# A change to a kernel

A Trainium2 kernel in raw Bass. Each change is traced through the code before it is run; then its result is given, and at the end why.

## The inputs

The reference program's inputs, by name, type and shape:

~~~text
x: float32 [4, 256, 256]
itok_BxS_13_99985: int32 [4, 256]
ctx_2048: float32 [4, 256, 256]
mask_1xSxS2_ff0: float32 [1, 256, 256]
L0_ffn_w1: float32 [1024, 256]
L0_ffn_w2: float32 [256, 1024]
L1_xattn_Wq: float32 [256, 2048]
L1_xattn_bq: float32 [2048]
L1_xattn_Wk: float32 [256, 512]
L1_xattn_bk: float32 [512]
L1_xattn_Wv: float32 [256, 512]
L1_xattn_bv: float32 [512]
L1_xattn_Wo: float32 [2048, 256]
L1_xattn_qn_w: float32 [128]
L1_xattn_kn_w: float32 [128]
L1_ffn_gate_w: float32 [256, 32]
L1_ffn_wg: float32 [32, 256, 96]
L1_ffn_wu: float32 [32, 256, 96]
L1_ffn_wd: float32 [32, 96, 256]
L1_ffn_sg: float32 [256, 192]
L1_ffn_su: float32 [256, 192]
L1_ffn_sd: float32 [192, 256]
~~~

## The kernel

This version passes the check below. Parts that the changes do not touch are left out, as marked.

~~~python
from contextlib import ExitStack
import concourse.bass as bass
from concourse import mybir
F32 = mybir.dt.float32
F32R = mybir.dt.float32r
BF16 = mybir.dt.bfloat16
I32 = mybir.dt.int32
ALU = mybir.AluOpType
ACT = mybir.ActivationFunctionType
AX = mybir.AxisListType
P = 128
MAGIC = 12582912.0
def build_program(nc, x, itok, ctx_in, mask_in, w1, w2, Wq, bq, Wk, bk, Wv, bv, Wo, qn_w, kn_w,
                  gate_w, wg, wu, wd, sg, su, sd, out):
    B, S, D = x.shape
    T = B * S
    NT = T // P
    ND = D // P
    NE0 = ctx_in.shape[0]
    SPAN = 12500 // NE0
    FF = w1.shape[0]
    NF = FF // P
    HD = qn_w.shape[0]
    NKV = Wk.shape[1] // HD
    NH = Wq.shape[1] // HD
    G = NH // NKV
    NE, _, FE = wg.shape
    FS = sg.shape[1]
    TOPK = 6
    HALF = T // 2
    NHALF = 2
    LN_EPS, Q_EPS, RMS_EPS = 1e-5, 1e-5, 1e-6
    with ExitStack() as ctx:
        stacks = [ctx]
        def sb(name, shape, dt=F32):
            return stacks[-1].enter_context(nc.sbuf_tensor(name, shape, dt))
        def sem(name):
            return ctx.enter_context(nc.semaphore(name))
# ... lines 39 to 44 left out
        ident = sb("ident", [P, P])
        identb = sb("identb", [P, P], BF16)
# ... lines 47 to 62 left out
        ps = ctx.enter_context(nc.psum_tensor("ps", [P, 8, 512], F32))
        psb = ps[:, :, :].rearrange("p a b -> p (a b)").bitcast(BF16).rearrange("p (a b) -> p a b", a=8)
        wq_r = sb("wq_r", [P, ND, G * HD])
        wkv_r = sb("wkv_r", [P, ND, 2 * HD])
        wo_r = sb("wo_r", [P, G, D])
        wq_h = sb("wq_h", [P, ND, G * HD], F32R)
        wq_l = sb("wq_l", [P, ND, G * HD], F32R)
        wkv_h = sb("wkv_h", [P, ND, 2 * HD], F32R)
        wkv_l = sb("wkv_l", [P, ND, 2 * HD], F32R)
        wo_h = sb("wo_h", [P, G, D], F32R)
        wo_l = sb("wo_l", [P, G, D], F32R)
# ... lines 74 to 124 left out
        HS = len(h_slots)
        H_LAG = 2
        H_LEAD = 4
# ... lines 128 to 135 left out
        EG = 4
        GF = EG * FE
        JT = GF // P
        NG = NE // EG
        M_LAG = 3
        WSS_BANK = 2
        WEIGHT_UNITS = (4, 6, 7, 9, 11, 12, 14)
        WSS_UNIT = 5
        sel = sb("sel", [3 * NE, NE * FE], BF16)
        cT = sb("cT", [3 * NE, T], BF16)
        wg_r = sb("wg_r", [P, ND, GF])
        wu_r = sb("wu_r", [P, ND, GF])
        wd_r = sb("wd_r", [P, JT, D])
        wg_h = sb("wg_h", [P, 2, ND, GF], F32R)
        wg_l = sb("wg_l", [P, 2, ND, GF], F32R)
        wu_h = sb("wu_h", [P, 2, ND, GF], F32R)
# ... lines 152 to 154 left out
        e_s = sb("e_s", [P, 2, HALF])
        e_h, e_l = (c[:, :, :].rearrange("p a b -> p (a b)")[:, 0:3 * HALF].rearrange("p (a b) -> p a b", a=3)
                    for c in (ctxT_h, ctxT_l))
        NS = 2
        FSH = FS // NS
        sgu_r = sb("sgu_r", [P, 2, ND, FS])
        sd_r = sb("sd_r", [FSH, NS, D])
        sgu_h, sgu_l = (w[:, 1, :, :].rearrange("p a b -> p (a b)").rearrange("p (m d f) -> p m d f", m=2, d=ND)
                        for w in (wg_h, wg_l))
        sd_h, sd_l = (w[0:FSH, 1, 0:NS, :] for w in (wd_h, wd_l))
        gs = sb("gs", [P, NT, NE + 2])
        grep = sb("grep", [P, NT, NE + 2])
        gtop = sb("gtop", [P, NT, 8])
        gsum = sb("gsum", [P, NT])
        grec = sb("grec", [P, NT])
        gc = sb("gc", [P, NT, NE])
        gparts = sb("gparts", [P, NT, 3, NE], BF16)
        yT = xn[:, :, :].rearrange("p a b -> p (a b)").rearrange("p (d t) -> p d t", d=ND)
        load = {n: sem("ld_" + n) for n in ("x0", "x1", "ctx0", "ctx1", "itok", "w1", "w2", "small", "bkv", "knq", "mask", "gate",
                                            "wq", "wkv", "wo", "moe", "shared")}
        consts_made = sem("consts_made")
        pool_step = sem("pool_step")
        dve_step = sem("dve_step")
        act_step = sem("act_step")
        stat_ready = sem("stat_ready")
        rstd_ready = sem("rstd_ready")
# ... lines 181 to 212 left out
        x2_ready = sem("x2_ready")
# ... lines 214 to 247 left out
        y_done = sem("y_done")
        y_added = sem("y_added")
        wo_used = sem("wo_used")
        gw_split = sem("gw_split")
        shared_split = sem("shared_split")
        moe_split = sem("moe_split")
        sel_made = sem("sel_made")
        sel_copied = sem("sel_copied")
        gate_ps = sem("gate_ps")
        gate_sig = sem("gate_sig")
        parts_ready = sem("parts_ready")
        cT_ps = sem("cT_ps")
        cT_ready = sem("cT_ready")
        eg_ps = sem("eg_ps")
        eu_ps = sem("eu_ps")
        ec_ps = sem("ec_ps")
        e_silu = sem("e_silu")
        e_mult = sem("e_mult")
        e_comb = sem("e_comb")
        e_hi = sem("e_hi")
        e_lo = sem("e_lo")
        e_down = sem("e_down")
# ... lines 270 to 281 left out
        w_round = sem("w_round")
        pool_waits = sem("pool_waits")
        act_waits = sem("act_waits")
        NPAIR = NT // 2
        XT_BANKS = ((0, 1, 2, 3), (0, 2, 3, 4), (1, 1, 1, 3))
        CTX_UNITS = NHALF * ND
        SEL_CHUNKS = 4
        def three(pe, dst, wh, wl, vh, vl, start, stop, **kw):
            pe.matmul(dst, wh, vh, start=start, stop=False, **kw)
            pe.matmul(dst, wh, vl, start=False, stop=False, **kw)
            return pe.matmul(dst, wl, vh, start=False, stop=stop, **kw)
        block = ctx.enter_context(nc.Block())
        LAG_Q, LAG_S, LAG_MAX, LAG_EXP, LAG_T, LAG_PV, LAG_WO = 1, 2, 3, 4, 5, 6, 7
        NSTEP = B * G
        FIRST = LAG_WO
        UPG = JT * NHALF
        UNITS = 2 * UPG
        LAG_DOWN = 2
        def added_batch(k):
            j = k - LAG_WO
            return j // G if j >= 0 and j % G == G - 1 else None
        KV_LEAD = 5
        WO_LATE = (7,)
        KV_SPLIT = 10
        Q_SPLIT = (14, 15, 17, 18)
        WO_EARLY = (20, 21, 22)
        GATE_STEPS = [LAG_S + NSTEP, LAG_S + NSTEP + 1, LAG_WO + NSTEP - 1]
        def kv_batch(k):
            return (k + KV_LEAD) // G if (k + KV_LEAD) % G == 0 else None
        @block.sync
        def _(sp):
# ... lines 313 to 317 left out
            for n in range(NHALF):
                sp.dma_start(ctx_sb[:, n * NT // 2:(n + 1) * NT // 2, :],
                             ctx_v[:, n * NT // 2:(n + 1) * NT // 2, :]).then_inc(load[f"ctx{n}"], 16)
            sp.dma_start(itok_sb[:, :], itok.rearrange("b s -> (b s)").unsqueeze(0).broadcast_to([P, T])).then_inc(load["itok"], 16)
            sp.dma_start(w1_sb[:, :, :], w1.rearrange("(t p) d -> p t d", p=P)).then_inc(load["w1"], 16)
            sp.dma_start(w2_sb[:, :, :], w2.rearrange("(t p) d -> p t d", p=P)).then_inc(load["w2"], 16)
            sp.dma_start(smalls[0:NH, :], bq.rearrange("(h d) -> h d", d=HD)).then_inc(load["small"], 16)
            sp.dma_start(smalls[NH:NH + 1, :], qn_w.unsqueeze(0)).then_inc(load["small"], 16)
            sp.dma_start(smalls[NH + 1:NH + 2, :], kn_w.unsqueeze(0)).then_inc(load["small"], 16)
            sp.dma_start(bkv[:, 0, :], bk.unsqueeze(0).broadcast_to([P, NKV * HD])).then_inc(load["bkv"], 16)
            sp.dma_start(bkv[:, 1, :], bv.unsqueeze(0).broadcast_to([P, NKV * HD])).then_inc(load["bkv"], 16)
            sp.dma_start(qnb, qn_w.unsqueeze(0).broadcast_to([P, HD])).then_inc(load["knq"], 16)
            sp.dma_start(knq[:, :], kn_w.unsqueeze(0).broadcast_to([P, HD])).then_inc(load["knq"], 16)
            sp.dma_start(mask_sb[:, :, :], mask_in[0].rearrange("(t p) k -> p t k", p=P)).then_inc(load["mask"], 16)
            sp.dma_start(gw_r[:, :, :], gate_w.rearrange("(t p) e -> p t e", p=P)).then_inc(load["gate"], 16)
            def load_heads(kv, after):
                if after:
                    sp.wait_ge(kv_split, kv)
                sp.dma_start(wkv_r[:, :, 0:HD], Wk.rearrange("(t p) n -> p t n", p=P)[:, :, bass.ds(kv * HD, HD)]).then_inc(load["wkv"], 16)
                sp.dma_start(wkv_r[:, :, HD:2 * HD], Wv.rearrange("(t p) n -> p t n", p=P)[:, :, bass.ds(kv * HD, HD)]).then_inc(load["wkv"], 16)
                if after:
                    sp.wait_ge(wq_split, kv * G)
                sp.dma_start(wq_r[:, :, :], Wq.rearrange("(t p) n -> p t n", p=P)[:, :, bass.ds(kv * G * HD, G * HD)]).then_inc(load["wq"], 16)
                if after:
                    sp.wait_ge(wo_split, kv * G)
                sp.dma_start(wo_r[:, :, :], Wo.rearrange("(h p) n -> p h n", p=P)[:, bass.ds(kv * G, G), :]).then_inc(load["wo"], 16)
            load_heads(0, False)
            sp.wait_ge(x2_ready, NT)
            for n, w in enumerate((sg, su)):
                sp.dma_start(sgu_r[:, n, :, :], w.rearrange("(t p) f -> p t f", p=P)).then_inc(load["shared"], 16)
            sp.dma_start(sd_r[:, :, :], sd.rearrange("(t p) d -> p t d", p=FSH)).then_inc(load["shared"], 16)
            wd_v = wd.rearrange("e f d -> (e f) d").rearrange("(j p) d -> p j d", p=P)
            def load_experts(g):
                for t in range(ND):
                    sp.dma_start(wg_r[:, t, :].rearrange("p (e f) -> p e f", f=FE),
                                 wg[bass.ds(g * EG, EG), t * P:(t + 1) * P, :].rearrange("e p f -> p e f")).then_inc(load["moe"], 16)
                    sp.dma_start(wu_r[:, t, :].rearrange("p (e f) -> p e f", f=FE),
                                 wu[bass.ds(g * EG, EG), t * P:(t + 1) * P, :].rearrange("e p f -> p e f")).then_inc(load["moe"], 16)
                sp.dma_start(wd_r[:, :, :], wd_v[:, bass.ds(g * JT, JT), :]).then_inc(load["moe"], 16)
            load_experts(0)
            with sp.Fori(1, NKV) as kv:
                load_heads(kv, True)
            sp.wait_ge(sel_made, SEL_CHUNKS)
            for part in range(1, 3):
                sp.dma_start(sel[part * NE:(part + 1) * NE, :], sel[0:NE, :]).then_inc(sel_copied, 16)
            with sp.Fori(1, NG) as g:
                sp.wait_ge(moe_split, g * 6)
                load_experts(g)
            out_v = out.rearrange("b (t p) d -> p (b t) d", p=P)
            for n in range(NT // 2):
                sp.wait_ge(out_ready, n + 1)
                sp.dma_start(out_v[:, 2 * n:2 * n + 2, :], x_sb[:, 2 * n:2 * n + 2, :]).then_inc(stored, 16)
            sp.wait_ge(stored, 16 * (NT // 2))
        def wait_alone(eng, semaphore, value, passed):
            eng.wait_ge(semaphore, value)
            if not isinstance(value, int):
                eng.sem_inc(passed, 1)
        def run_attention(eng, body):
            for k in range(FIRST):
                body(0, k, False)
            with eng.Fori(0, NKV - 1) as i:
                for k in range(FIRST, FIRST + NSTEP):
                    body(i, k, False)
            for k in range(FIRST, FIRST + NSTEP):
                body(NKV - 1, k, True)
        def run_experts(eng, body):
            for k in range(LAG_DOWN):
                body(0, k, False)
            with eng.Fori(0, NG // 2 - 1) as i:
                for k in range(LAG_DOWN, LAG_DOWN + UNITS):
                    body(i, k, False)
            for k in range(LAG_DOWN, LAG_DOWN + UNITS):
                body(NG // 2 - 1, k, True)
        @block.gpsimd
        def _(pool):
            step = [0]
            def link(ins):
                step[0] += 1
                ins.then_inc(pool_step, 1)
                pool.wait_ge(pool_step, step[0])
# ... lines 398 to 406 left out
            def norm_scale(n, c):
                pool.wait_ge(stat_ready, n * NPAIR + c + 1)
                pool.tensor_tensor(rstd[:, 2 * c:2 * c + 2], veps[:, 2 * c:2 * c + 2], neg_half[:, 0:2],
                                   ALU.pow).then_inc(rstd_ready, 1)
            def split(h, l, r, done):
                step[0] += 1
                pool.tensor_copy(h, r).then_inc(pool_step, 1)
                pool.wait_ge(pool_step, step[0])
                pool.tensor_tensor(l, r, h.bitcast(F32), ALU.subtract).then_inc(done, 1)
# ... lines 416 to 468 left out
            def split_in_loop(h, l, r, done, value):
                pool.tensor_copy(h, r).then_inc(chain, 1)
                pool.wait_ge(chain, value)
                pool.tensor_tensor(l, r, h.bitcast(F32), ALU.subtract).then_inc(done, 1)
            def attention(i, k, last):
                def live(j):
                    return j >= 0 and not (last and j >= NSTEP)
# ... lines 476 to 492 left out
                if b is not None and not (last and b >= B):
# ... lines 494 to 497 left out
                    pool.tensor_tensor(v_l[:, b % B, :, :], kv_sb[:, :, HD:2 * HD], v_h[:, b % B, :, :].bitcast(F32),
                                       ALU.subtract).then_inc(v_split, 1)
                if k in WO_LATE:
                    h = len(WO_EARLY) + WO_LATE.index(k)
                    if h == len(WO_EARLY):
                        wait_alone(pool, load["wo"], 16 * i + 16, pool_waits)
                        wait_alone(pool, y_added, B * i + 1, pool_waits)
                    split_in_loop(wo_h[:, h, :], wo_l[:, h, :], wo_r[:, h, :], wo_split, 9 * i + 1 + WO_LATE.index(k))
                if last:
                    if k > WO_LATE[-1]:
                        expert_preparations(k - WO_LATE[-1] - 1)
                    return
                if k < FIRST:
                    return
                if k == KV_SPLIT:
                    wait_alone(pool, load["wkv"], 32 * i + 64, pool_waits)
                    wait_alone(pool, kv_ps, B * i + B, pool_waits)
                    split_in_loop(wkv_h[:, :, :], wkv_l[:, :, :], wkv_r[:, :, :], kv_split, 9 * i + len(WO_LATE) + 1)
                if k in Q_SPLIT:
                    h = Q_SPLIT.index(k)
                    if h == 0:
                        wait_alone(pool, load["wq"], 16 * i + 32, pool_waits)
                    wait_alone(pool, q_ps, NSTEP * i + NSTEP - G + h + 1, pool_waits)
                    split_in_loop(wq_h[:, :, h * HD:(h + 1) * HD], wq_l[:, :, h * HD:(h + 1) * HD],
                                  wq_r[:, :, h * HD:(h + 1) * HD], wq_split, 9 * i + len(WO_LATE) + 2 + h)
                if k in WO_EARLY:
                    h = WO_EARLY.index(k)
                    if h == 0:
                        wait_alone(pool, load["wo"], 16 * i + 32, pool_waits)
                    wait_alone(pool, wo_used, NSTEP * i + NSTEP - G + h + 1, pool_waits)
                    split_in_loop(wo_h[:, h, :], wo_l[:, h, :], wo_r[:, h, :], wo_split, 9 * i + len(WO_LATE) + 2 + G + h)
            def expert_preparations(n):
                if n < SEL_CHUNKS:
                    w = NE * FE // SEL_CHUNKS
                    part = sel[0:NE, n * w:(n + 1) * w]
                    if n == 0:
                        pool.wait_ge(x2_ready, NT)
                    link(pool.memset(part, 1.0))
                    link(pool.affine_select(out=part, in_=part, compare_op=ALU.is_ge, fill=0.0, base=n * w,
                                            pattern=[[1, w]], channel_multiplier=-FE))
                    pool.affine_select(out=part, in_=part, compare_op=ALU.is_ge, fill=0.0, base=FE - 1 - n * w,
                                       pattern=[[-1, w]], channel_multiplier=FE).then_inc(sel_made, 1)
                elif n < SEL_CHUNKS + 2:
                    m = n - SEL_CHUNKS
                    if m == 0:
                        pool.wait_ge(load["shared"], 48)
                    split(sgu_h[:, m, :, :], sgu_l[:, m, :, :], sgu_r[:, m, :, :], shared_split)
                elif n == SEL_CHUNKS + 2:
                    split(sd_h[:, :, :], sd_l[:, :, :], sd_r[:, :, :], shared_split)
                elif n < SEL_CHUNKS + 9:
                    if n == SEL_CHUNKS + 3:
                        pool.wait_ge(load["moe"], 16 * (2 * ND + 1))
                    split_group_part(0, 0, n - SEL_CHUNKS - 3)
            def split_group_part(g, slot, n):
                if n < 2 * ND:
                    w, t = (wg_h, wg_l, wg_r) if n < ND else (wu_h, wu_l, wu_r), n % ND
                    h, l, r = w[0][:, slot, t, :], w[1][:, slot, t, :], w[2][:, t, :]
                else:
                    part = slice(0, 2) if n == 2 * ND else slice(2, JT)
                    h, l, r = wd_h[:, slot, part, :], wd_l[:, slot, part, :], wd_r[:, part, :]
                pool.tensor_copy(h, r).then_inc(moe_chain, 1)
                pool.wait_ge(moe_chain, g * 6 + n + 1)
                pool.tensor_tensor(l, r, h.bitcast(F32), ALU.subtract).then_inc(moe_split, 1)
            norm_scale(2, 1)
            attention(0, 1 - KV_LEAD, False)
            attention(0, 2 - KV_LEAD, False)
            for c in range(2, NPAIR):
                norm_scale(2, c)
            run_attention(pool, attention)
            norm_scale(3, NPAIR - 1)
            def split_group(g, slot):
                wait_alone(pool, load["moe"], (g + 1) * 16 * (2 * ND + 1), pool_waits)
                wait_alone(pool, e_down, (g - 1) * UPG + NS * NHALF, pool_waits)
                for n in range(6):
                    split_group_part(g, slot, n)
            split_group(1, 1)
            with pool.Fori(1, NG // 2) as i:
# ... lines 575 to 577 left out
        def _(pe):
            def norm_transposes(m, c):
                pe.wait_ge(xn_ready, m * NPAIR + c + 1)
                for d in range(ND):
                    for t in range(2):
                        last = pe.transpose(ps[:, XT_BANKS[m][c], (2 * d + t) * P:(2 * d + t + 1) * P],
                                            xn[:, 2 * c + t, d * P:(d + 1) * P], ident[:, :])
                last.then_inc(xT_ps, 1)
# ... lines 586 to 647 left out
            def quantised_transposes(c):
                pe.wait_ge(xq_ready, c + 1)
                for d in range(ND):
                    for t in range(2):
                        last = pe.transpose(psb[:, 4 + c, (2 * d + t) * P:(2 * d + t + 1) * P],
                                            xq[:, 2 * c + t, d * P:(d + 1) * P], identb[:, :])
                last.then_inc(xqT_ps, 1)
            def ffn_up(t):
                pe.wait_ge(xqT_ready, t // 2 + 1)
                if t >= 2:
                    pe.wait_ge(h_ready, t - 1)
                for h in range(2):
                    for d in range(ND):
                        last = pe.matmul(ps[:, 2 * (t % 2) + h, :], xqT[:, d, t * P:(t + 1) * P],
                                         w1T[:, d, h * 512:(h + 1) * 512], start=(d == 0), stop=(d == ND - 1))
                last.then_inc(h_ps, 1)
            def ffn_transpose(t):
                pe.wait_ge(hq_ready, t + 1)
                if t >= 2:
                    pe.wait_ge(hT_ready, t - 1)
                for f in range(NF):
                    last = pe.transpose(psb[:, 4 + t % 2, f * P:(f + 1) * P], h_q[:, t % 2, f * P:(f + 1) * P], identb[:, :])
                last.then_inc(hT_ps, 1)
            def ffn_down(t):
                pe.wait_ge(hT_ready, t + 1)
                if t >= 2:
                    pe.wait_ge(x2_ready, t - 1)
                for f in range(NF):
                    last = pe.matmul(ps[:, 6 + t % 2, 0:D], hT[:, t % 2, f, :], w2T[:, f, :], start=(f == 0), stop=(f == NF - 1))
                last.then_inc(y_ps, 1)
            def attention(i, k, last_turn):
                g = NSTEP * i
                def live(j):
                    return j >= 0 and not (last_turn and j >= NSTEP)
# ... lines 682 to 777 left out
            def gate(c):
                pe.wait_ge(xT_lo, 2 * NPAIR + c + 1)
                if c == 0:
                    pe.wait_ge(gw_split, 1)
                    pe.wait_ge(s_scaled, NSTEP * NKV - 1)
                for t in range(2 * c, 2 * c + 2):
                    for d in range(ND):
                        last = three(pe, ps[:, 2, t * NE:(t + 1) * NE], xT_h[:, d, t * P:(t + 1) * P],
                                     xT_l[:, d, t * P:(t + 1) * P], gw_h[:, d, :], gw_l[:, d, :], d == 0, d == ND - 1)
                last.then_inc(gate_ps, 1)
# ... lines 788 to 811 left out
            def shared_up(u):
                f, n = u // NHALF, u % NHALF
                tok = slice(n * HALF, (n + 1) * HALF)
                if u == 0:
                    pe.wait_ge(xT_lo, 2 * NPAIR + 3)
                if u == 1:
                    pe.wait_ge(gate_sig, 1)
                if u >= 2:
                    pe.wait_ge(e_comb, u - 1)
                for m, done in ((0, eg_ps), (1, eu_ps)):
                    for d in range(ND):
                        last = three(pe, ps[0:FSH, 2 * (u % 2) + m, :], sgu_h[:, m, d, f * FSH:(f + 1) * FSH],
                                     sgu_l[:, m, d, f * FSH:(f + 1) * FSH], xT_h[:, d, tok], xT_l[:, d, tok], d == 0, d == ND - 1)
                    last.then_inc(done, 1)
            def shared_down(u):
                f, n = u // NHALF, u % NHALF
                pe.wait_ge(e_lo, u + 1)
                for d in range(ND):
                    last = three(pe, ps[:, 4 + ND * n + d, :], sd_h[:, f, d * P:(d + 1) * P], sd_l[:, f, d * P:(d + 1) * P],
                                 e_h[0:FSH, u % 3, :], e_l[0:FSH, u % 3, :], f == 0, False, skip_group_check=True)
                last.then_inc(e_down, 1)
            pe.wait_ge(shared_split, 3)
            SU = NS * NHALF
            shared_up(0)
            norm_transposes(2, NPAIR - 1)
            gate(NPAIR - 1)
            for u in range(1, SU):
                shared_up(u)
                if u >= 2:
                    shared_down(u - 2)
            shared_down(SU - 2)
            pe.wait_ge(parts_ready, 1)
            pe.wait_ge(e_comb, SU)
            for t in range(NT):
                last = pe.transpose(psb[0:3 * NE, 2, t * P:(t + 1) * P],
                                    gparts[:, t, :, :].rearrange("p a e -> p (a e)"), identb[:, :])
            last.then_inc(cT_ps, 1)
            shared_down(SU - 1)
            pe.wait_ge(sel_copied, 32)
            def experts(i, k, last_turn):
                u0 = UNITS * i + SU
                if not (last_turn and k >= UNITS):
                    slot, f, n = k // UPG % 2, k % UPG // NHALF, k % NHALF
                    tok = slice(n * HALF, (n + 1) * HALF)
                    if k % UPG == 0:
                        pe.wait_ge(moe_split, 6 * (2 * i + k // UPG + 1))
                    pe.wait_ge(e_comb, u0 + k - 1)
                    for m, wh, wl, done in ((0, wg_h, wg_l, eg_ps), (1, wu_h, wu_l, eu_ps)):
                        for d in range(ND):
                            last = three(pe, ps[:, 2 * (k % 2) + m, :], wh[:, slot, d, f * P:(f + 1) * P],
                                         wl[:, slot, d, f * P:(f + 1) * P], xT_h[:, d, tok], xT_l[:, d, tok],
                                         d == 0, d == ND - 1)
                        last.then_inc(done, 1)
                    pe.wait_ge(e_silu, u0 + k + 1)
                    if k == 0:
                        pe.wait_ge(cT_ready, 1)
                    col = (2 * i + k // UPG) * GF + f * P
                    pe.matmul(ps[:, 2 * (k % 2), :], sel[:, bass.ds(col, P)], cT[:, tok], start=True, stop=True).then_inc(ec_ps, 1)
                j = k - LAG_DOWN
                if j >= 0:
                    slot, f, n = j // UPG % 2, j % UPG // NHALF, j % NHALF
                    pe.wait_ge(e_lo, u0 + j + 1)
                    for d in range(ND):
                        last = three(pe, ps[:, 4 + ND * n + d, :], wd_h[:, slot, f, d * P:(d + 1) * P],
                                     wd_l[:, slot, f, d * P:(d + 1) * P], e_h[:, j % 3, :], e_l[:, j % 3, :],
                                     False, last_turn and j >= UNITS - NHALF, skip_group_check=True)
                    last.then_inc(e_down, 1)
# ... lines 879 to 887 left out
        def _(act):
            act.wait_ge(consts_made, 1)
            act.activation(k_ss[:, :], neg_half[:, :], ACT.Silu)
            def norm_high(m, c):
                act.wait_ge(xT_ps, m * NPAIR + c + 1)
                act.activation(xT_h[:, :, 2 * c * P:2 * (c + 1) * P],
                               ps[:, XT_BANKS[m][c], :].rearrange("p (d t) -> p d t", d=ND), ACT.Copy).then_inc(xT_hi, 1)
# ... lines 895 to 901 left out
            def m_high(u):
                act.wait_ge(masked, u + 1)
                if u >= 3:
                    act.wait_ge(down_done, u - 2)
                act.activation(m_h[:, u % 3, :], m_t[:, u % 2, :], ACT.Copy).then_inc(m_hi, 1)
# ... lines 907 to 931 left out
            def quantised(c):
                act.wait_ge(x_rounded, c + 1)
                act.activation(xq[:, 2 * c:2 * c + 2, :], xn[:, 2 * c:2 * c + 2, :], ACT.Identity,
                               bias=neg_magic[:, 0:1]).then_inc(x_integers, 1)
            def quantised_copy(c):
                act.wait_ge(xqT_ps, c + 1)
                act.activation(xqT[:, :, 2 * c * P:2 * (c + 1) * P],
                               psb[:, 4 + c, 0:2 * ND * P].rearrange("p (d t) -> p d t", d=ND), ACT.Copy).then_inc(xqT_ready, 1)
            def hidden(t):
                act.wait_ge(h_ps, t + 1)
                if t % 2 == 0:
                    act.wait_ge(act_scale_ready, t // 2 + 1)
                if t >= HS:
                    act.wait_ge(h_integers, t - HS + 1)
                act.activation(h_slots[t % HS], ps[:, 2 * (t % 2):2 * (t % 2) + 2, :].rearrange("p a b -> p (a b)"),
                               ACT.Gelu, scale=adeq[:, t:t + 1]).then_inc(h_ready, 1)
            def hT_copy(t):
                act.wait_ge(hT_ps, t + 1)
                if t >= 2:
                    act.wait_ge(y_ps, t - 1)
                act.activation(hT[:, t % 2, :, :].rearrange("p a b -> p (a b)"), psb[:, 4 + t % 2, :], ACT.Copy).then_inc(hT_ready, 1)
            def attention(i, k, last_turn):
                g = NSTEP * i
                def live(j):
                    return j >= 0 and not (last_turn and j >= NSTEP)
# ... lines 957 to 1012 left out
            act.wait_ge(gate_ps, NPAIR)
            act.activation(gs[:, :, 0:NE], ps[:, 2, 0:NT * NE].rearrange("p (t e) -> p t e", e=NE), ACT.Sigmoid).then_inc(gate_sig, 1)
            SU = NS * NHALF
            for u in range(SU + 1):
                if u < SU:
                    act.wait_ge(eg_ps, u + 1)
                    if u >= 2:
                        act.wait_ge(e_lo, u - 1)
                    act.activation(e_s[0:FSH, u % 2, :], ps[0:FSH, 2 * (u % 2), :], ACT.Silu).then_inc(e_silu, 1)
                if u >= 1:
                    j = u - 1
                    act.wait_ge(e_comb, j + 1)
                    if j >= 3:
                        act.wait_ge(e_down, j - 2)
                    act.activation(e_h[0:FSH, j % 3, :], e_s[0:FSH, j % 2, :], ACT.Copy).then_inc(e_hi, 1)
            act.wait_ge(cT_ps, 1)
            act.activation(cT[:, :], psb[0:3 * NE, 2, :], ACT.Copy).then_inc(cT_ready, 1)
            def experts(i, k, last_turn):
                u0 = UNITS * i + SU
                j = k - 1
                if j >= 0 and not (last_turn and j >= UNITS):
                    act.wait_ge(e_comb, u0 + j + 1)
                    act.wait_ge(e_down, u0 + j - 2)
                    act.activation(e_h[:, j % 3, :], e_s[:, j % 2, :], ACT.Copy).then_inc(e_hi, 1)
                if not (last_turn and k >= UNITS):
                    act.wait_ge(eg_ps, u0 + k + 1)
                    act.wait_ge(e_lo, u0 + k - 1)
                    act.activation(e_s[:, k % 2, :], ps[:, 2 * (k % 2), :], ACT.Silu).then_inc(e_silu, 1)
            run_experts(act, experts)
            for n in range(NHALF):
                act.wait_ge(e_down, NG * UPG + SU - 1 + n)
                for d in range(ND):
                    act.activation(yT[:, d, n * HALF:(n + 1) * HALF], ps[:, 4 + ND * n + d, :], ACT.Copy).then_inc(yT_ready, 1)
        @block.vector
        def _(dve):
            step = [0]
            def mark(ins):
                step[0] += 1
                ins.then_inc(dve_step, 1)
                return step[0]
            def after(n):
                dve.wait_ge(dve_step, n)
            def link(ins):
                after(mark(ins))
            def stats(t):
                return dve.bn_stats(stat6[:, t, :], x_sb[:, t, :])
            def mean_variance(t):
                return dve.bn_aggr(mv[:, t, :], stat6[:, t, :])
            def variance_eps(c):
                dve.tensor_scalar(veps[:, 2 * c:2 * c + 2], mv[:, 2 * c:2 * c + 2, 1], LN_EPS, None, ALU.add).then_inc(stat_ready, 1)
            def pair_stats(c):
                stats(2 * c)
                link(stats(2 * c + 1))
                mean_variance(2 * c)
                link(mean_variance(2 * c + 1))
                variance_eps(c)
            def norm(n, c):
                dve.wait_ge(rstd_ready, n * NPAIR + c + 1)
                for t in range(2 * c, 2 * c + 2):
                    last = dve.tensor_scalar(xn[:, t, :], x_sb[:, t, :], mv[:, t, 0:1], rstd[:, t:t + 1],
                                             ALU.subtract, ALU.mult)
                return last
            def last_added(b):
                dve.wait_ge(y_added, B * (NKV - 1) + b + 2)
                pair_stats(b)
            def norm_low(m, c):
                dve.wait_ge(xT_hi, m * NPAIR + c + 1)
                tok = slice(2 * c * P, 2 * (c + 1) * P)
                dve.tensor_tensor(xT_l[:, :, tok], ps[:, XT_BANKS[m][c], :].rearrange("p (d t) -> p d t", d=ND),
                                  xT_h[:, :, tok].bitcast(F32), ALU.subtract).then_inc(xT_lo, 1)
# ... lines 1083 to 1088 left out
            def expert_mask(e):
                if e == 0:
                    dve.wait_ge(load["itok"], 16)
                    ins = dve.tensor_scalar(emask[:, e, :], itok_sb[:, :], float(SPAN), None, ALU.is_lt)
                elif e == NE0 - 1:
                    ins = dve.tensor_scalar(emask[:, e, :], itok_sb[:, :], float(SPAN * e), None, ALU.is_ge)
                else:
                    dve.wait_ge(emask_made, e)
                    link(dve.tensor_scalar(above, itok_sb[:, :], float(SPAN * (e + 1)), None, ALU.is_ge))
                    ins = dve.scalar_tensor_tensor(out=emask[:, e, :], in0=itok_sb[:, :], scalar=float(SPAN * e),
                                                   in1=above, op0=ALU.is_ge, op1=ALU.subtract)
                ins.then_inc(emask_made, 1)
            def ctx_low(c):
                n, d = c // ND, c % ND
                tok = slice(n * HALF, (n + 1) * HALF)
                dve.wait_ge(ctxT_hi, c + 1)
                dve.tensor_tensor(ctxT_l[:, d, tok], ps[:, 4 + c, :], ctxT_h[:, d, tok].bitcast(F32),
                                  ALU.subtract).then_inc(ctxT_lo, 1)
# ... lines 1107 to 1134 left out
            def gate_unit(u):
                dve.wait_ge(silu_done, u + 1)
                if u >= 2:
                    dve.wait_ge(m_lo, u - 1)
                dve.tensor_tensor(m_t[:, u % 2, :], m_s[:, u % 2, :], ps[:, u % 4, :], ALU.mult).then_inc(gated, 1)
            def low_unit(u):
                dve.wait_ge(m_hi, u + 1)
                dve.tensor_tensor(m_l[:, u % 3, :], m_t[:, u % 2, :], m_h[:, u % 3, :].bitcast(F32),
                                  ALU.subtract).then_inc(m_lo, 1)
# ... lines 1144 to 1198 left out
                def live(j):
                    return j >= 0 and not (last_turn and j >= NSTEP)
# ... lines 1201 to 1335 left out
            def combine_weights(n):
                if n == 0:
                    dve.wait_ge(gate_sig, 1)
                    for t in range(NT):
                        last = dve.max(gtop[:, t, :], gs[:, t, 0:NE])
                    link(last)
                    link(dve.tensor_reduce(gsum[:, :], gtop[:, :, 0:TOPK], AX.X, ALU.add))
                    link(dve.memset(gtop[:, :, TOPK:8], -1.0))
                elif n == 1:
                    for t in range(NT):
                        last = dve.match_replace(out=grep[:, t, :], in_to_replace=gtop[:, t, :], in_values=gs[:, t, :],
                                                 imm_value=0.0)
                    link(dve.tensor_scalar(gsum[:, :], gsum[:, :], 1e-20, None, ALU.add))
                    link(dve.reciprocal(grec[:, :], gsum[:, :]))
                    link(dve.tensor_tensor(gc[:, :, :], gs[:, :, 0:NE], grep[:, :, 0:NE], ALU.subtract))
                    link(dve.tensor_tensor(gc[:, :, :], gc[:, :, :], grec[:, :].unsqueeze(2).broadcast_to([P, NT, NE]), ALU.mult))
                else:
                    for part in range(3):
                        last = dve.tensor_copy(gparts[:, :, part, :], gc[:, :, :])
                        if part < 2:
                            link(last)
                            link(dve.tensor_tensor(gc[:, :, :], gc[:, :, :], gparts[:, :, part, :], ALU.subtract))
                    last.then_inc(parts_ready, 1)
            SU = NS * NHALF
            for u in range(SU + 1):
                if u >= 1:
                    j = u - 1
                    dve.wait_ge(e_hi, j + 1)
                    dve.tensor_tensor(e_l[0:FSH, j % 3, :], e_s[0:FSH, j % 2, :], e_h[0:FSH, j % 3, :].bitcast(F32),
                                      ALU.subtract).then_inc(e_lo, 1)
                if u < SU:
                    dve.wait_ge(e_silu, u + 1)
                    dve.wait_ge(eu_ps, u + 1)
                    dve.tensor_tensor(e_s[0:FSH, u % 2, :], e_s[0:FSH, u % 2, :], ps[0:FSH, 2 * (u % 2) + 1, :],
                                      ALU.mult).then_inc(e_comb, 1)
                if u < 3:
                    combine_weights(u)
            def experts(i, k, last_turn):
                u0 = UNITS * i + SU
                j = k - 1
                if j >= 0 and not (last_turn and j >= UNITS):
                    dve.wait_ge(e_hi, u0 + j + 1)
                    dve.tensor_tensor(e_l[:, j % 3, :], e_s[:, j % 2, :], e_h[:, j % 3, :].bitcast(F32), ALU.subtract).then_inc(e_lo, 1)
                if not (last_turn and k >= UNITS):
                    dve.wait_ge(e_silu, u0 + k + 1)
                    dve.wait_ge(eu_ps, u0 + k + 1)
                    dve.tensor_tensor(e_s[:, k % 2, :], e_s[:, k % 2, :], ps[:, 2 * (k % 2) + 1, :], ALU.mult).then_inc(e_mult, 1)
                    dve.wait_ge(e_mult, UNITS * i + k + 1)
                    dve.wait_ge(ec_ps, UNITS * i + k + 1)
                    dve.tensor_tensor(e_s[:, k % 2, :], e_s[:, k % 2, :], ps[:, 2 * (k % 2), :], ALU.mult).then_inc(e_comb, 1)
            run_experts(dve, experts)
            for n in range(NT // 2):
                dve.wait_ge(yb_ps, n + 1)
                xb = x_sb[:, 2 * n:2 * n + 2, :].rearrange("p a b -> p (a b)")
                dve.tensor_tensor(xb, xb, ps[:, n, :], ALU.add).then_inc(out_ready, 1)
_INS = ['x', 'itok_BxS_13_99985', 'ctx_2048', 'mask_1xSxS2_ff0', 'L0_ffn_w1', 'L0_ffn_w2', 'L1_xattn_Wq', 'L1_xattn_bq',
        'L1_xattn_Wk', 'L1_xattn_bk', 'L1_xattn_Wv', 'L1_xattn_bv', 'L1_xattn_Wo', 'L1_xattn_qn_w', 'L1_xattn_kn_w',
        'L1_ffn_gate_w', 'L1_ffn_wg', 'L1_ffn_wu', 'L1_ffn_wd', 'L1_ffn_sg', 'L1_ffn_su', 'L1_ffn_sd']
_OUTS = [((4, 256, 256), 'float32')]
def kernel(**inputs):
# ... lines 1396 to 1401 left out
    for name in _INS:
        a = _np.ascontiguousarray(inputs[name])
        arrays[f"in_{name}_dram"] = a
        args.append(nc.dram_tensor(f"in_{name}_dram", a.shape, _mybir.dt.from_np(a.dtype), kind="ExternalInput").ap())
    for i, (shape, dtype) in enumerate(_OUTS):
        dt = _mybir.dt.from_np(_np.dtype(dtype))
        args.append(nc.dram_tensor(f"out_{i}_dram", shape, dt, kind="ExternalOutput").ap())
# ... lines 1409 to 1412 left out
~~~

## The check

Each version is built for the chip and then run in the instruction-level simulator with its race detector on. The run must end, and the outputs must be finite and agree with the reference within bounds. A version can fail by a data race, a semaphore race, a deadlock, NaN or inf, wrong values, a read of memory that it has not written, or a refusal by the build. The simulator fills memory that was never written with NaN and refuses most reads of bytes that still belong to an earlier tile. The race detector takes semaphore waits and drains, with what follows from them, as order. Queue order serves between TensorE's matmuls and transposes, except in the row-tile case below; on another engine it does not order a compute instruction's write after an earlier compute instruction's read, whatever the distance. It also counts as data races, when nothing orders them, two engines on one PSUM bank and 32-partition quadrant, reads included; two matmuls from different row tiles of one tiling mode into one bank and quadrant; and two Pool instructions in which different Q7 cores both read or both write the same 16 partitions, the cores being counted from each operand's start partition. A wait on an engine's compute instruction covers its earlier compute instructions. Most reads of SBUF or PSUM bytes last written under another tensor's name are refused, padding included.

## Change 1, to the kernel above

~~~diff
--- before.py
+++ after.py
@@ -141,8 +141,10 @@
         WSS_BANK = 2
         WEIGHT_UNITS = (4, 6, 7, 9, 11, 12, 14)
         WSS_UNIT = 5
-        sel = sb("sel", [3 * NE, NE * FE], BF16)
-        cT = sb("cT", [3 * NE, T], BF16)
+        cT = sb("cT", [NE, T])
+        c_dram = nc.dram_tensor("combine_weights", [NE, T], F32, kind="Internal").ap()
+        comb = [[w[:, :, :].bitcast(F32).rearrange("p a b -> p (a b)") for w in ws]
+                for ws in ((wq_h, wq_l, wo_h), (wo_l, wq_r, wo_r))]
         wg_r = sb("wg_r", [P, ND, GF])
         wu_r = sb("wu_r", [P, ND, GF])
         wd_r = sb("wd_r", [P, JT, D])
@@ -168,10 +170,9 @@
         gsum = sb("gsum", [P, NT])
         grec = sb("grec", [P, NT])
         gc = sb("gc", [P, NT, NE])
-        gparts = sb("gparts", [P, NT, 3, NE], BF16)
         yT = xn[:, :, :].rearrange("p a b -> p (a b)").rearrange("p (d t) -> p d t", d=ND)
         load = {n: sem("ld_" + n) for n in ("x0", "x1", "ctx0", "ctx1", "itok", "w1", "w2", "small", "bkv", "knq", "mask", "gate",
-                                            "wq", "wkv", "wo", "moe", "shared")}
+                                            "wq", "wkv", "wo", "moe", "shared", "comb0", "comb1")}
         consts_made = sem("consts_made")
         pool_step = sem("pool_step")
         dve_step = sem("dve_step")
@@ -251,16 +252,14 @@
         gw_split = sem("gw_split")
         shared_split = sem("shared_split")
         moe_split = sem("moe_split")
-        sel_made = sem("sel_made")
-        sel_copied = sem("sel_copied")
+        c_stored = sem("combine_weights_stored")
         gate_ps = sem("gate_ps")
         gate_sig = sem("gate_sig")
-        parts_ready = sem("parts_ready")
+        c_ready = sem("combine_weights_ready")
         cT_ps = sem("cT_ps")
         cT_ready = sem("cT_ready")
         eg_ps = sem("eg_ps")
         eu_ps = sem("eu_ps")
-        ec_ps = sem("ec_ps")
         e_silu = sem("e_silu")
         e_mult = sem("e_mult")
         e_comb = sem("e_comb")
@@ -285,7 +284,6 @@
         NPAIR = NT // 2
         XT_BANKS = ((0, 1, 2, 3), (0, 2, 3, 4), (1, 1, 1, 3))
         CTX_UNITS = NHALF * ND
-        SEL_CHUNKS = 4
         def three(pe, dst, wh, wl, vh, vl, start, stop, **kw):
             pe.matmul(dst, wh, vh, start=start, stop=False, **kw)
             pe.matmul(dst, wh, vl, start=False, stop=False, **kw)
@@ -297,12 +295,14 @@
         UPG = JT * NHALF
         UNITS = 2 * UPG
         LAG_DOWN = 2
+        COMB_DMAS = JT + EG - 1
         def added_batch(k):
             j = k - LAG_WO
             return j // G if j >= 0 and j % G == G - 1 else None
         KV_LEAD = 5
         WO_LATE = (7,)
         KV_SPLIT = 10
+        PREPARE = (9, 10, 12, 13, 14, 15)
         Q_SPLIT = (14, 15, 17, 18)
         WO_EARLY = (20, 21, 22)
         GATE_STEPS = [LAG_S + NSTEP, LAG_S + NSTEP + 1, LAG_WO + NSTEP - 1]
@@ -357,12 +357,26 @@
             load_experts(0)
             with sp.Fori(1, NKV) as kv:
                 load_heads(kv, True)
-            sp.wait_ge(sel_made, SEL_CHUNKS)
-            for part in range(1, 3):
-                sp.dma_start(sel[part * NE:(part + 1) * NE, :], sel[0:NE, :]).then_inc(sel_copied, 16)
-            with sp.Fori(1, NG) as g:
-                sp.wait_ge(moe_split, g * 6)
-                load_experts(g)
+            def load_combine(g, slot):
+                for j in range(JT):
+                    for e in range(EG):
+                        lo, hi = max(j * P, e * FE), min((j + 1) * P, (e + 1) * FE)
+                        if lo < hi:
+                            sp.dma_start(comb[slot][j][lo - j * P:hi - j * P, :],
+                                         c_dram[bass.ds(g * EG + e, 1), :].broadcast_to([hi - lo, T])).then_inc(load[f"comb{slot}"], 16)
+            sp.wait_ge(moe_split, 6)
+            load_experts(1)
+            sp.wait_ge(cT_ready, 1)
+            sp.dma_start(c_dram[:, :], cT[:, :]).then_inc(c_stored, 16)
+            sp.wait_ge(c_stored, 16)
+            for g in range(2):
+                load_combine(g, g)
+            with sp.Fori(1, NG // 2) as i:
+                for slot in range(2):
+                    sp.wait_ge(moe_split, 6 * (2 * i + slot))
+                    load_experts(2 * i + slot)
+                    sp.wait_ge(e_comb, NS * NHALF + (2 * i + slot - 1) * UPG)
+                    load_combine(2 * i + slot, slot)
             out_v = out.rearrange("b (t p) d -> p (b t) d", p=P)
             for n in range(NT // 2):
                 sp.wait_ge(out_ready, n + 1)
@@ -504,8 +518,8 @@
                         wait_alone(pool, y_added, B * i + 1, pool_waits)
                     split_in_loop(wo_h[:, h, :], wo_l[:, h, :], wo_r[:, h, :], wo_split, 9 * i + 1 + WO_LATE.index(k))
                 if last:
-                    if k > WO_LATE[-1]:
-                        expert_preparations(k - WO_LATE[-1] - 1)
+                    if k in PREPARE:
+                        expert_preparations(PREPARE.index(k))
                     return
                 if k < FIRST:
                     return
@@ -527,27 +541,16 @@
                     wait_alone(pool, wo_used, NSTEP * i + NSTEP - G + h + 1, pool_waits)
                     split_in_loop(wo_h[:, h, :], wo_l[:, h, :], wo_r[:, h, :], wo_split, 9 * i + len(WO_LATE) + 2 + G + h)
             def expert_preparations(n):
-                if n < SEL_CHUNKS:
-                    w = NE * FE // SEL_CHUNKS
-                    part = sel[0:NE, n * w:(n + 1) * w]
+                if n < 2:
                     if n == 0:
-                        pool.wait_ge(x2_ready, NT)
-                    link(pool.memset(part, 1.0))
-                    link(pool.affine_select(out=part, in_=part, compare_op=ALU.is_ge, fill=0.0, base=n * w,
-                                            pattern=[[1, w]], channel_multiplier=-FE))
-                    pool.affine_select(out=part, in_=part, compare_op=ALU.is_ge, fill=0.0, base=FE - 1 - n * w,
-                                       pattern=[[-1, w]], channel_multiplier=FE).then_inc(sel_made, 1)
-                elif n < SEL_CHUNKS + 2:
-                    m = n - SEL_CHUNKS
-                    if m == 0:
                         pool.wait_ge(load["shared"], 48)
-                    split(sgu_h[:, m, :, :], sgu_l[:, m, :, :], sgu_r[:, m, :, :], shared_split)
-                elif n == SEL_CHUNKS + 2:
+                    split(sgu_h[:, n, :, :], sgu_l[:, n, :, :], sgu_r[:, n, :, :], shared_split)
+                elif n == 2:
                     split(sd_h[:, :, :], sd_l[:, :, :], sd_r[:, :, :], shared_split)
-                elif n < SEL_CHUNKS + 9:
-                    if n == SEL_CHUNKS + 3:
+                else:
+                    if n == 3:
                         pool.wait_ge(load["moe"], 16 * (2 * ND + 1))
-                    split_group_part(0, 0, n - SEL_CHUNKS - 3)
+                    split_group_part(0, 0, n - 3)
             def split_group_part(g, slot, n):
                 if n < 2 * ND:
                     w, t = (wg_h, wg_l, wg_r) if n < ND else (wu_h, wu_l, wu_r), n % ND
@@ -565,6 +568,8 @@
                 norm_scale(2, c)
             run_attention(pool, attention)
             norm_scale(3, NPAIR - 1)
+            for n in range(len(PREPARE), 3 + 6):
+                expert_preparations(n)
             def split_group(g, slot):
                 wait_alone(pool, load["moe"], (g + 1) * 16 * (2 * ND + 1), pool_waits)
                 wait_alone(pool, e_down, (g - 1) * UPG + NS * NHALF, pool_waits)
@@ -835,19 +840,19 @@
             shared_up(0)
             norm_transposes(2, NPAIR - 1)
             gate(NPAIR - 1)
-            for u in range(1, SU):
-                shared_up(u)
-                if u >= 2:
-                    shared_down(u - 2)
-            shared_down(SU - 2)
-            pe.wait_ge(parts_ready, 1)
-            pe.wait_ge(e_comb, SU)
+            shared_up(1)
+            shared_up(2)
+            shared_down(0)
+            shared_up(3)
+            pe.wait_ge(c_ready, 1)
             for t in range(NT):
-                last = pe.transpose(psb[0:3 * NE, 2, t * P:(t + 1) * P],
-                                    gparts[:, t, :, :].rearrange("p a e -> p (a e)"), identb[:, :])
+                last = pe.transpose(ps[0:NE, 6 + t // (NT // 2), t % (NT // 2) * P:(t % (NT // 2) + 1) * P],
+                                    gc[:, t, :], ident[:, :])
             last.then_inc(cT_ps, 1)
-            shared_down(SU - 1)
-            pe.wait_ge(sel_copied, 32)
+            shared_down(2)
+            pe.wait_ge(cT_ready, 1)
+            shared_down(1)
+            shared_down(3)
             def experts(i, k, last_turn):
                 u0 = UNITS * i + SU
                 if not (last_turn and k >= UNITS):
@@ -862,11 +867,6 @@
                                          wl[:, slot, d, f * P:(f + 1) * P], xT_h[:, d, tok], xT_l[:, d, tok],
                                          d == 0, d == ND - 1)
                         last.then_inc(done, 1)
-                    pe.wait_ge(e_silu, u0 + k + 1)
-                    if k == 0:
-                        pe.wait_ge(cT_ready, 1)
-                    col = (2 * i + k // UPG) * GF + f * P
-                    pe.matmul(ps[:, 2 * (k % 2), :], sel[:, bass.ds(col, P)], cT[:, tok], start=True, stop=True).then_inc(ec_ps, 1)
                 j = k - LAG_DOWN
                 if j >= 0:
                     slot, f, n = j // UPG % 2, j % UPG // NHALF, j % NHALF
@@ -1025,8 +1025,9 @@
                     if j >= 3:
                         act.wait_ge(e_down, j - 2)
                     act.activation(e_h[0:FSH, j % 3, :], e_s[0:FSH, j % 2, :], ACT.Copy).then_inc(e_hi, 1)
-            act.wait_ge(cT_ps, 1)
-            act.activation(cT[:, :], psb[0:3 * NE, 2, :], ACT.Copy).then_inc(cT_ready, 1)
+                if u == SU - 1:
+                    act.wait_ge(cT_ps, 1)
+                    act.activation(cT[:, :], ps[0:NE, 6:8, :].rearrange("p a b -> p (a b)"), ACT.Copy).then_inc(cT_ready, 1)
             def experts(i, k, last_turn):
                 u0 = UNITS * i + SU
                 j = k - 1
@@ -1341,21 +1342,15 @@
                     link(last)
                     link(dve.tensor_reduce(gsum[:, :], gtop[:, :, 0:TOPK], AX.X, ALU.add))
                     link(dve.memset(gtop[:, :, TOPK:8], -1.0))
-                elif n == 1:
+                else:
                     for t in range(NT):
                         last = dve.match_replace(out=grep[:, t, :], in_to_replace=gtop[:, t, :], in_values=gs[:, t, :],
                                                  imm_value=0.0)
                     link(dve.tensor_scalar(gsum[:, :], gsum[:, :], 1e-20, None, ALU.add))
                     link(dve.reciprocal(grec[:, :], gsum[:, :]))
                     link(dve.tensor_tensor(gc[:, :, :], gs[:, :, 0:NE], grep[:, :, 0:NE], ALU.subtract))
-                    link(dve.tensor_tensor(gc[:, :, :], gc[:, :, :], grec[:, :].unsqueeze(2).broadcast_to([P, NT, NE]), ALU.mult))
-                else:
-                    for part in range(3):
-                        last = dve.tensor_copy(gparts[:, :, part, :], gc[:, :, :])
-                        if part < 2:
-                            link(last)
-                            link(dve.tensor_tensor(gc[:, :, :], gc[:, :, :], gparts[:, :, part, :], ALU.subtract))
-                    last.then_inc(parts_ready, 1)
+                    dve.tensor_tensor(gc[:, :, :], gc[:, :, :], grec[:, :].unsqueeze(2).broadcast_to([P, NT, NE]),
+                                      ALU.mult).then_inc(c_ready, 1)
             SU = NS * NHALF
             for u in range(SU + 1):
                 if u >= 1:
@@ -1368,7 +1363,7 @@
                     dve.wait_ge(eu_ps, u + 1)
                     dve.tensor_tensor(e_s[0:FSH, u % 2, :], e_s[0:FSH, u % 2, :], ps[0:FSH, 2 * (u % 2) + 1, :],
                                       ALU.mult).then_inc(e_comb, 1)
-                if u < 3:
+                if u < 2:
                     combine_weights(u)
             def experts(i, k, last_turn):
                 u0 = UNITS * i + SU
@@ -1381,8 +1376,11 @@
                     dve.wait_ge(eu_ps, u0 + k + 1)
                     dve.tensor_tensor(e_s[:, k % 2, :], e_s[:, k % 2, :], ps[:, 2 * (k % 2) + 1, :], ALU.mult).then_inc(e_mult, 1)
                     dve.wait_ge(e_mult, UNITS * i + k + 1)
-                    dve.wait_ge(ec_ps, UNITS * i + k + 1)
-                    dve.tensor_tensor(e_s[:, k % 2, :], e_s[:, k % 2, :], ps[:, 2 * (k % 2), :], ALU.mult).then_inc(e_comb, 1)
+                    slot, f, n = k // UPG % 2, k % UPG // NHALF, k % NHALF
+                    if k % UPG == 0:
+                        dve.wait_ge(load[f"comb{slot}"], 16 * COMB_DMAS * (i + 1))
+                    dve.tensor_tensor(e_s[:, k % 2, :], e_s[:, k % 2, :], comb[slot][f][:, n * HALF:(n + 1) * HALF],
+                                      ALU.mult).then_inc(e_comb, 1)
             run_experts(dve, experts)
             for n in range(NT // 2):
                 dve.wait_ge(yb_ps, n + 1)
~~~

### Trace

1. Hunks in order.
- `sel` goes. `cT` becomes `[NE, T]` fp32, `c_dram` is new, and `comb[2][3]` views `wq_h, wq_l, wo_h` / `wo_l, wq_r, wo_r`.
- `gparts` goes; `load["comb0"]` and `load["comb1"]` are added.
- `sel_made`, `sel_copied` and `ec_ps` go. `parts_ready` becomes `c_ready`, and `c_stored` is new.
- `SEL_CHUNKS` goes; `COMB_DMAS = JT + EG - 1` and `PREPARE` are added.
- SP: `load_combine`, a store to `c_dram`, and the group loop unrolled by two slots.
- Pool: preparations renumbered, with leftovers run after attention.
- PE: fp32 transposes into banks 6 and 7, shared downs in order 0, 2, 1, 3, and the combine matmul removed.
- ACT: `cT` copied at `u == SU - 1`.
- DVE: `combine_weights` shortened; the expert product reads `comb` after a wait on `load[f"comb{slot}"]`.

2. Sizes. Output (4, 256, 256) gives T=1024, NT=8, ND=2. `WO_LATE` plus `WO_EARLY` cover four heads, so G=4. Taking HD=128, both `ND*G*HD` and `G*D` are 1024, equal to T, so each view holds one full row. The six parts per group (`g * 6`, `slice(2, JT)`) fit JT=3: GF=384, FE=96, UPG=6, UNITS=12. The exact NE is not needed; `3 * NE` partitions fitted before, so `NE` do now. SBUF shrinks: `sel` and `gparts` leave and `cT` grows by only 2 KiB.

3. Does `COMB_DMAS` match the DMAs issued? j=0: e0 rows 0-96, e1 rows 96-128. j=1: e1 0-64, e2 64-128. j=2: e2 0-32, e3 32-128. That is six, and 3+4-1=6, so a slot's load adds 96. All 128 partitions of each view are written.

4. Are the weight buffers free when `load_combine(0, 0)` writes them? SP waits `cT_ready` 1; ACT gave it after `cT_ps`, which PE gave after all its attention matmuls. Pool's reads of `wq_r` and `wo_r` lie before the `wq_split` and `wo_split` increments that the attention matmuls rely on. PE's attention waits are partly left out, so this leans on their unchanged form. Writes and reads stay under one tensor name.

5. DRAM round trip: the store increments `c_stored`, then `sp.wait_ge(c_stored, 16)` precedes the reads. The Trainium skill (DMA: Bandwidth & Descriptors) says that two DMAs through one engine are unordered and that a wait for the full 16 is what orders them; that wait is present. `c_dram` is written once.

6. Banks 6 and 7. Transposes write `ps[0:NE, 6 + t // 4, ...]`, fp32 in and out. Units 0 and 2 accumulate in 4 and 5; units 1 and 3 in 6 and 7. `pe.wait_ge(cT_ready, 1)` stands before `shared_down(1)`, so ACT's read is over. Unit 1 has f=0 and therefore start=True, clearing the transposes' bits and overwriting; unit 3 accumulates after it. `c_ready` follows DVE's wait on `e_silu` 2, past the attention readers on ACT and DVE.

7. Does the changed down order break `e_down` counts? ACT for j=3 waits 1, and the first down is unit 0, the previous user of slot 0: correct. Expert j=0 rewrites slot 0, used by unit 3, while waiting only for 4+0-2=2. However, it also waits `e_comb` 5, which needs `eu_ps` 5, issued by PE after `shared_down(3)`; that wait covers it. Pool's group 1 waits 4, all shared downs.

8. Deadlock at the hand-over? PE reaches the transposes after `shared_up(3)` (`e_comb` 2). DVE gives `c_ready` after its u=1 unit. ACT at u=3 needs `eg_ps` 4 and `e_comb` 3, gives `e_hi` 3, then waits `cT_ps`; the transposes wait on nothing from that point. `shared_down(2)` gets `e_lo` 3, ACT copies, then at u=4 gives `e_hi` 4, so `shared_down(3)` proceeds. No cycle.

9. Removed `ec_ps` and bank reuse: k+2 writes banks 0/1 or 2/3 after `e_comb` u0+k+1, by which time DVE has multiplied unit k and waited for its Silu. Closed. Both DVE inputs `e_s` and `comb` start at partition 0. Pool's dropped `x2_ready` wait is replaced through `load["shared"]` 48, issued by SP after `x2_ready`.

10. SP loop. For g=2: `moe_split` 12, load experts, `e_comb` 4+(2-1)*6=10, then `load_combine(2, 0)`. Count 10 means that group 0 is finished with slot 0. For g=3: 16, group 1 finished. The write-after-read side holds.

11. DVE's read-after-write side. The wait is
`if k % UPG == 0: dve.wait_ge(load[f"comb{slot}"], 16 * COMB_DMAS * (i + 1))`.
`run_experts` peels k=0, 1 and then runs k from 2 to 13 inside the loop. By hand:
- i=0, k=0: slot 0, value 96, group 0: right.
- i=0, k=6: slot 1, value 96, group 1: right.
- i=0, k=12: `slot = k // UPG % 2` is 0, and the group is 2*0+2=2. Its rows come from the second load of `comb0`, complete at 192. The wait asks for 96, already met since k=0.
PE's parallel wait, `6 * (2 * i + k // UPG + 1)`, does carry k//UPG=2 and gives 18; the DVE wait does not.

12. Can another chain order `load_combine(2, 0)` before that read? PE's `moe_split` 18 rests on `load["moe"]` for group 2, issued before `load_combine(2, 0)`; its completion says nothing of the later DMAs. Pool waits for no comb load. `e_comb`, `e_mult`, `eu_ps` and `e_silu` carry no comb completion. So k=12 and k=13 read `comb[0][0]` while DMAs into `wq_h` are unordered with them. k=2..5 of i=1 repeat this for `comb[0][1]` and `comb[0][2]`, as no wait falls there.

13. The loop has `NG // 2 - 1` trips, and `pool.Fori(1, NG // 2)` exists for further groups. With several pairs of groups, i=0, k=12 runs. At i=1, k=12 the wait is 192, which leaves out group 4's DMAs, released by `e_comb` 22: a data race too, but later. Slot 1 waits correctly at k=6.

14. Weighing: the first fault met is the unordered DMA write of `wq_h` against DVE's read for group 2, present on every schedule. Stale weights giving wrong values are only possible, and the race on group 4's rows comes one trip later. The forecast is a data race reported on the `comb` slot 0 buffers.

Verdict before the run: it fails with a data race (chance of passing: 3 in 100).

### Result

The version failed with a data race.

~~~text
RaceCondition: Single-core race (core 0)
READ(wq_h) without proper synchronization with prior op WRITE(wq_h) that updates ld_comb0 to 112, but this READ only waited on ld_comb0 >= 96. The prior op is SDMA packets on HWDGE queue of SP (qSPDynamicHW) engines 0,1,2,3,4,5,6,7,8,9,10,11,12,13,14,15 (#63 on engine 0).
Prior Instruction I-172 :  SP DMACopy out=[dt.float32@wq_h_set:[[1024, 96], [1, 1024]], R64[SP_bcreg0_lo:SP_bcreg0_hi]] in=[dt.float32@combine_weights_set:R[SP_tmp_170][[0, 96], [1, 1024]], R64[SP_bcreg0_lo:SP_bcreg0_hi]] queue=qSPDynamicHW mode=Copy oob_is_err=True cce_op=AluOpType.bypass single_packet=False ant_dge_precooked=True  update:S[ld_comb0]+=16
Current Instruction I-6337 : DVE TensorTensor wait:S[ld_comb0]>=R[DVE_tmp_6279] out=[dt.float32@e_s_set:[[1024, 128], [1, 512]]] in=[dt.float32@e_s_set:[[1024, 128], [1, 512]], dt.float32@wq_h_set:[[1024, 128], [1, 512]]] op=AluOpType.mult  update:S[e_comb]++1
~~~

## Trying a fix

Step 11 found this. The DVE read of `wq_h`, `comb[0][0]`, asks `ld_comb0` for 96, group 0's six loads; the SP write that lifts it to 112 is group 2's first. At `k == 12` the target must be 192, so `k // UNITS` has to be added.

~~~diff
--- before.py
+++ after.py
@@ -1379,5 +1379,5 @@
                     slot, f, n = k // UPG % 2, k % UPG // NHALF, k % NHALF
                     if k % UPG == 0:
-                        dve.wait_ge(load[f"comb{slot}"], 16 * COMB_DMAS * (i + 1))
+                        dve.wait_ge(load[f"comb{slot}"], 16 * COMB_DMAS * (i + k // UNITS + 1))
                     dve.tensor_tensor(e_s[:, k % 2, :], e_s[:, k % 2, :], comb[slot][f][:, n * HALF:(n + 1) * HALF],
                                       ALU.mult).then_inc(e_comb, 1)
~~~

Slot 0 now waits for 96, 192, 288 and so on, slot 1 as before. Group 4's loads follow `e_comb` 22, hence DVE's wait for 192, so the shared count is safe. No deadlock arises: group 2's loads need only `moe_split` 12 and `e_comb` 10, both reached before `k == 12`. What remains is a fault in later groups that the early stop hid, or wrong values at the end; neither shows in the printed lines. Chance of passing: 92 in 100.

The patched version passed the check.

The run confirms that the first fault is gone and that no later fault, in order or in values, follows it in the simulator; the patched version was not run on a chip. The patch cures the fault: it raises the target at `k == 12` alone, and DVE then waits for exactly the six loads that the next products read. It gives up no part of the change. No other printed place needs mending.

## Why change 1 failed

The deciding rule is in the Trainium skill (DMA: Bandwidth & Descriptors): only the full completion count shows that the data has landed. Before the change the product read PSUM behind `ec_ps`, counted per unit by `UNITS * i + k + 1`, which carries past a turn. A chip has the same hazard, and late data would give group 0's weights. How often that occurs was not measured.

The trace in hindsight. The forecast was right. Step 11 decided it, with step 12 excluding any other chain. Recounted: release counts 10, 16 and 22, and 288 needed for group 4. In the patched version DVE waits for 192 before `e_comb` can reach 22 and release group 4's loads. Steps 4 and 6 rested partly on attention lines left out; the passing run supports them in the simulator only.

To carry over. When a per-group wait is put into a software-pipelined loop whose steps run past one turn, compute its target at the wrapped step (here k = 12) and check that it includes the next turn's loads.
